# A change to a kernel

A Trainium2 kernel in raw Bass. Each change is traced through the code before it is run; then its result is given, and at the end why.

## The inputs

The reference program's inputs, by name, type and shape:

~~~text
x: float32 [4, 512, 256]
ctx_1024: float32 [4, 512, 256]
mask_SxS2_bk1: bool [512, 512]
L0_xattn_Wq: float32 [256, 256]
L0_xattn_bq: float32 [256]
L0_xattn_Wk: float32 [256, 256]
L0_xattn_bk: float32 [256]
L0_xattn_Wv: float32 [256, 256]
L0_xattn_bv: float32 [256]
L0_xattn_Wo: float32 [256, 256]
L0_xattn_bo: float32 [256]
L0_ffn_W1: float32 [8, 256, 1024]
L0_ffn_b1: float32 [8, 1024]
L0_ffn_W2: float32 [8, 1024, 256]
L0_ffn_b2: float32 [8, 256]
L0_ffn_Wr: float32 [256, 8]
L0_ffn_br: float32 [8]
L1_xattn_wq_w: float32 [256, 1024]
L1_xattn_wq_b: float32 [1024]
L1_xattn_wk_w: float32 [256, 1024]
L1_xattn_wk_b: float32 [1024]
L1_xattn_wv_w: float32 [256, 1024]
L1_xattn_wv_b: float32 [1024]
L1_xattn_mk: float32 [1, 128, 1024]
L1_xattn_mv: float32 [1, 128, 1024]
L1_xattn_wo_w: float32 [1024, 256]
L1_xattn_wo_b: float32 [256]
L1_ffn_qweights: int32 [6, 256, 256]
L1_ffn_scales: float32 [6, 256, 16]
L1_ffn_biases: float32 [6, 256]
L1_ffn_lora_a: float32 [6, 32, 256]
L1_ffn_lora_b: float32 [6, 256, 32]
L1_ffn_ln_gamma: float32 [3, 256]
L1_ffn_ln_beta: float32 [3, 256]
~~~

## The kernel

This version passes the check below. Parts that the changes do not touch are left out, as marked.

~~~python
from contextlib import ExitStack
import concourse.bass as bass
from concourse import mybir
F32 = mybir.dt.float32
F32R = mybir.dt.float32r
BF16 = mybir.dt.bfloat16
I32 = mybir.dt.int32
U32 = mybir.dt.uint32
U8 = mybir.dt.uint8
ALU = mybir.AluOpType
ACT = mybir.ActivationFunctionType
AX = mybir.AxisListType.X
P = 128
B, S, D = 4, 512, 256
NT = S // P
DC = D // P
N_TILES = B * NT
EPS = 1e-5
H0, DH0 = 16, 16
SLOT = 32
# ... lines 21 to 25 left out
H1, DK = 16, 64
MEM = P
PAIRS = H1 // 2
KT1 = NT + 1
NLIN, LR, GROUP = 6, 32, 16
E, FF = 8, 1024
FC = FF // P
CT = 256
TT = CT // P
TILES = B * S // CT + E - 1
# ... lines 36 to 45 stand in the diff
        if not isinstance(at, int) or at > 0:
            eng.wait_ge(self.sem, at)
    def wait_apart(self, eng, b, n, met, at):
        value = self.at(b, n)
        if not isinstance(value, int):
            value = eng.to_reg(value)
        eng.wait_ge(met, at)
        eng.wait_ge(self.sem, value)
def attention0(nc, x_all, A, held):
    with ExitStack() as ctx:
        def sb(name, shape, dt=F32):
            return ctx.enter_context(nc.sbuf_tensor("a0_" + name, shape, dt))
        def ps(name, shape, dt=F32):
            return ctx.enter_context(nc.psum_tensor("a0_" + name, shape, dt))
        def sem(name):
            return ctx.enter_context(nc.semaphore("a0_" + name))
        HALF = H0 // 2 * SLOT
        wq, wk = sb("wq", [P, DC, D]), sb("wk", [P, DC, D])
        wv = sb("wv", [P, DC, H0 * SLOT])
        wo = sb("wo", [P, NG0, D])
        bv = sb("bv", [P, H0 * SLOT])
        bo = sb("bo", [P, D])
        bqk = sb("bqk", [P, 2, 2])
# ... lines 69 to 83 left out
        full = sb("full", [P, 2, S])
        hi = sb("hi", [P, 2, S], F32R)
        lo = sb("lo", [P, 2, S], F32R)
# ... lines 87 to 93 left out
        recip = sb("recip", [P, S])
        o_norm = sb("o_norm", [P, NG0, S])
        p_s = ps("p_s", [P, 2, 2, S])
        p_m = ps("p_m", [P, 2, S])
        p_o = ps("p_o", [P, S])
# ... lines 99 to 106 left out
        PARTS = len(STEPS)
        N_MAX = G0 * NT
        def steps(g, j, ahead):
            for what in STEPS[j]:
                if what in ("query", "key") and (g % 2 or g and not ahead):
                    continue
                if what == "value" and g != 0:
                    continue
                if what == "rows" and (g != 1 or not ahead):
                    continue
                if what == "sums" and g == 0:
                    continue
                if what in ("maximum", "turn") and g + 1 >= NG0 and not ahead:
                    continue
                yield what
        FILLS = {"query": 1, "key": 1, "maximum": 1, "turn": 1, "value": 1, "rows": NT, "sums": 1}
        DVE_FILLS = {"maximum": 1, "value": 1, "rows": NT, "sums": 1}
        def fills(kinds, last_g=NG0 - 1):
            return sum(kinds.get(w, 0) for g in range(last_g + 1) for j in range(PARTS) for w in steps(g, j, True))
        BEFORE = NT + 2 + 2 + N_MAX + 1
        DVE_BEFORE = NT + 2 + N_MAX
        AT_END = 2 + 1 + NT
# ... lines 129 to 131 left out
        ctx_in = Count(sem("ctx_in"), 16)
        stats_done = Count(sem("stats_done"), 3)
        rstd_ready = Count(sem("rstd_ready"), 1)
        xn_ready = Count(sem("xn_ready"), 1)
        biased = Count(sem("biased"), 1)
        m_full = Count(sem("m_full"), fills(FILLS) + AT_END, BEFORE)
        m_free = Count(sem("m_free"), fills(DVE_FILLS) + AT_END, DVE_BEFORE)
        hi_ready = Count(sem("hi_ready"), 4)
        split_ready = Count(sem("split_ready"), 4)
        stacked = Count(sem("stacked"), 16 * 12)
        mx_ready = Count(sem("mx_ready"), NG0)
        nm_ready = Count(sem("nm_ready"), NG0)
        nm_in = Count(sem("nm_in"), 16 * NG0)
        s_full = Count(sem("s_full"), NG0 * PARTS)
        exp_done = Count(sem("exp_done"), NG0 * PARTS)
        pv_done = Count(sem("pv_done"), NG0 * NT)
        o_read = Count(sem("o_read"), NG0)
        norm_ready = Count(sem("norm_ready"), NG0)
        block = ctx.enter_context(nc.Block())
        class Fill:
            def __init__(self, start=0):
                self.n = start
            def bank(self):
                self.n += 1
                return p_m[:, (BEFORE + self.n - 1) % 2, :]
        @block.sync
        def _(sp):
# ... lines 159 to 183 left out
            def turn(b, ahead):
                for g in range(NG0):
                    if g % 2 == 0 and (ahead or g == 0):
                        stack(b, g // 2 + 1)
                    if ahead or g + 1 < NG0:
                        bring_maxima(b, g + 1)
                    if g == 0 and ahead:
                        m_full.wait(sp, b, fills(FILLS, 0))
                        sp.dma_start(ctx_t[:], A["ctx_t"][b + 1]).then_inc(ctx_in.sem, 16)
# ... lines 193 to 245 left out
            def read_output(b, g):
                pv_done.wait(act, b, NT * (g + 1))
                act.activation(o_norm[:, g, :], p_o[:], ACT.Copy).then_inc(o_read.sem, 1)
            def turn(b, ahead):
                fill = Fill()
                for g in range(NG0):
                    for j in range(PARTS):
                        heads = 0
                        for what in steps(g, j, ahead):
                            if what in ("query", "key"):
                                m = fill.bank()
                                m_full.wait(act, b, fill.n)
                                project(b, g // 2 + 1, ("query", "key").index(what), m)
                            elif what in FILLS:
                                for _ in range(FILLS[what]):
                                    fill.bank()
                            elif what == "score":
                                heads += 1
                                if heads == 2:
                                    exps(b, g, j)
                            elif what == "times_v" and j == 0 and g:
                                read_output(b, g - 1)
                read_output(b, NG0 - 1)
                norm_ready.wait(act, b, NG0)
# ... lines 270 to 309 left out
            def split(b, half, n):
                hi_ready.wait(dve, b, 2 * half + n + 1)
                if n == 0:
                    stacked.wait(dve, b, 16 * 6 * half)
                dve.tensor_tensor(lo[:, n, :], full[:, n, :], hi[:, n, :].bitcast(F32),
                                  ALU.subtract).then_inc(split_ready.sem, 1)
# ... lines 316 to 325 left out
            def normalize(b, fill, freed, g):
                m = fill.bank()
                if g:
                    norm_ready.wait(dve, b, g)
                m_full.wait(dve, b, fill.n)
                dve.reciprocal(recip[:], m).then_inc(m_free.sem, 1)
                m_free.wait(dve, b, freed)
                dve.tensor_tensor(o_norm[:, g, :], o_norm[:, g, :], recip[:], ALU.mult).then_inc(norm_ready.sem, 1)
# ... lines 334 to 404 left out
            class Banks(Fill):
                def __init__(self, b, start=0, freed=0):
                    super().__init__(start)
                    self.b, self.freed, self.readers = b, freed, []
                def free(self, count=m_free, n=None):
                    if len(self.readers) >= 2:
                        before, at = self.readers[-2]
                        before.wait(pe, self.b, at)
                    if n is None:
                        self.freed += 1
                        n = self.freed
                    self.readers.append((count, n))
                    return self.bank()
            def done(mm):
                mm.then_inc(m_full.sem, 1)
# ... lines 420 to 475 left out
            def times_v(b, g, kt):
                exp_done.wait(pe, b, PARTS * g + 2 * kt + 2)
                if kt == 0 and g:
                    o_read.wait(pe, b, g)
                for i in range(G0):
                    h = G0 * (g % 2) + i
                    mm = pe.matmul(p_o[SLOT * i:SLOT * (i + 1), :], v[:, g // 2, kt, SLOT * h:SLOT * (h + 1)],
                                   probs[:, (2 * kt + i // 2) % 4, i % 2, :], start=(kt == 0), stop=(kt == NT - 1))
                mm.then_inc(pv_done.sem, 1)
# ... lines 485 to 544 left out
def mixture(nc, x_all, A, held):
    with ExitStack() as ctx:
        def sb(name, shape, dt=F32):
            return ctx.enter_context(nc.sbuf_tensor("e_" + name, shape, dt))
        def ps(name, shape, dt=F32):
            return ctx.enter_context(nc.psum_tensor("e_" + name, shape, dt))
        def sem(name):
            return ctx.enter_context(nc.semaphore("e_" + name))
# ... lines 553 to 560 left out
        before = sb("before", [P, P])
# ... lines 562 to 575 left out
        total = sb("total", [P, N_TILES])
# ... lines 577 to 582 left out
        first = sb("first", [P, E])
# ... lines 584 to 586 left out
        rows = sb("rows", [P, RING, TT, D])
# ... lines 588 to 594 left out
        back = sb("back", [P, N_TILES, D])
# ... lines 596 to 601 left out
        stats_done, rstd_ready, xn_ready = sem("stats_done"), sem("rstd_ready"), sem("xn_ready")
# ... lines 603 to 616 left out
        scaled = sem("scaled")
# ... lines 618 to 716 left out
        def _(dve):
# ... lines 718 to 728 left out
            def scale_rows(u):
                dve.wait_ge(rstd_ready, u + 1)
                for t in range(NT * u, NT * (u + 1)):
                    last = dve.tensor_scalar(xn_all[:, t, :], x_all[:, t, :], mean_var[:, t, 0:1], rstd[:, t:t + 1],
# ... lines 733 to 856 left out
class Attention1Weights:
    HD = H1 * DK
    LOADS = 16 * 7
    def __init__(self, nc, ctx):
        def sb(name, shape):
            return ctx.enter_context(nc.sbuf_tensor("a1_" + name, shape, F32))
        self.wq, self.wk, self.wv = (sb(name, [P, DC, self.HD]) for name in ("wq", "wk", "wv"))
        self.wo = sb("wo", [P, PAIRS, D])
        self.bv = sb("bv", [P, self.HD])
        self.bo = sb("bo", [P, D])
        self.bqk = sb("bqk", [P, 2, PAIRS])
        self.loaded = ctx.enter_context(nc.semaphore("a1_weights_in"))
    def load(self, sp, A):
        for dst, src in ((self.bqk[:], A["L1_bqk"]), (self.wq[:], A["L1_wq"]), (self.wk[:], A["L1_wk"]),
                         (self.wv[:], A["L1_wv"]), (self.wo[:], A["L1_wo"]),
                         (self.bv[:], A["L1_bv"].partition_broadcast(P)),
                         (self.bo[:], A["L1_bo"].partition_broadcast(P))):
            sp.dma_start(dst, src).then_inc(self.loaded, 16)
def attention1(nc, x_all, A, held):
    with ExitStack() as ctx:
        def sb(name, shape, dt=F32):
            return ctx.enter_context(nc.sbuf_tensor("a1_" + name, shape, dt))
        def ps(name, shape, dt=F32):
            return ctx.enter_context(nc.psum_tensor("a1_" + name, shape, dt))
        def sem(name):
            return ctx.enter_context(nc.semaphore("a1_" + name))
        HD = H1 * DK
        ROWS = DK + 1
        HELD = 4
        BRING, RANK = 3, 2
        assert PAIRS % HELD == 0
        wq, wk, wv, wo, bv, bo, bqk = held.wq, held.wk, held.wv, held.wo, held.bv, held.bo, held.bqk
        ident = sb("ident", [P, P])
        ones = sb("ones", [P, DK])
        ctx_t = sb("ctx_t", [P, DC, S])
        xn_t = sb("xn_t", [P, DC, S])
        stats = sb("stats", [P, NT, 6])
# ... lines 894 to 900 stand in the diff
        k_hl = sb("k_hl", [P, 2 * HELD, S], F32R)
        q_lm = sb("q_lm", [ROWS, 2 * HELD, S], F32R)
        k_h1 = sb("k_h1", [ROWS, 2 * HELD, S], F32R)
        mem_hl = sb("mem_hl", [P, 2, PAIRS, MEM], F32R)
        mem_h1 = sb("mem_h1", [ROWS, 2, PAIRS, MEM], F32R)
        v = sb("v", [P, 2, NT, 2 * P])
        mem_v = sb("mem_v", [P, HD])
        probs = sb("probs", [P, KT1, 2, S])
        max_ctx = sb("max_ctx", [P, 2 * NT])
        max_mem = sb("max_mem", [P, 2 * NT])
# ... lines 911 to 916 stand in the diff
        p_m = ps("p_m", [P, 2, S])
# ... lines 918 to 977 stand in the diff
                sp.dma_start(dst, src).then_inc(loaded, 16)
            sp.wait_ge(prep, 3)
            for dst, part in ((mem_hl[0:DK], hi), (mem_hl[DK:P], lo), (mem_h1[0:DK], hi)):
                sp.dma_start(dst.rearrange("p i a n -> p i (a n)").bitcast(F32),
                             part[:].rearrange("p a n -> p (a n)").bitcast(F32)).then_inc(mem_in, 16)
            def stack(b, p):
                for n in range(2):
                    split_ready.wait(sp, b, 2 * p + n + 1)
                    parts = (((q_hh[0:DK], hi), (q_hh[DK:P], hi), (q_lm[0:DK], lo)),
                             ((k_hl[0:DK], hi), (k_hl[DK:P], lo), (k_h1[0:DK], hi)))[n]
                    for dst, part in parts:
                        sp.dma_start(dst[:, 2 * (p % HELD):2 * (p % HELD) + 2, :].bitcast(F32),
                                     part[:, n, :].bitcast(F32)).then_inc(stacked.sem, 16)
            def bring_maxima(b, p):
                nm_ready.wait(sp, b, p + 1)
                s = 2 * (p % HELD)
                sp.dma_start(q_lm[DK:ROWS, s:s + 2, :].bitcast(F32), neg_max[:].bitcast(F32))\
                  .then_inc(nm_in.sem, 16)
            def turn(b, ahead):
                for p in range(PAIRS):
                    if ahead or p + BRING < PAIRS:
                        stack(b, p + BRING)
                    if p == PAIRS - BRING - 1 and ahead:
                        m_full.wait(sp, b, fills(FILLS, p, 2))
                        sp.dma_start(ctx_t[:], A["ctx_t"][b + 1]).then_inc(ctx_in.sem, 16)
                    if ahead or p + RANK < PAIRS:
                        bring_maxima(b, p + RANK)
            sp.dma_start(ctx_t[:], A["ctx_t"][0]).then_inc(ctx_in.sem, 16)
            for p in range(BRING):
# ... lines 1007 to 1013 stand in the diff
        def _(pool):
            pool.memset(ident[:], 0.0)
            pool.memset(ones[:], 1.0)
            pool.memset(minus_half[:], -0.5)
            pool.memset(k_h1[:].bitcast(F32), 1.0)
# ... lines 1019 to 1023 left out
            def invert_deviation(b):
                stats_done.wait(pool, b, 3 + 3)
                pool.tensor_tensor(rstd[:], rstd[:], minus_half[:], ALU.pow).then_inc(rstd_ready.sem, 1)
            def bias(b):
                xn_ready.wait(pool, b, 1 + 1)
                xb = x_all[:, bass.ds((b + 1) * NT, NT), :]
                pool.tensor_tensor(xb, xb, bo[:].unsqueeze(1).broadcast_to([P, NT, D]), ALU.add)\
                    .then_inc(biased.sem, 1)
            def add_tile(b, p, kt):
                if kt > 1:
                    tile_added.wait(pool, b, NT * p + kt - 1)
                pv_done.wait(pool, b, KT1 * p + kt + 1)
                pool.tensor_tensor(probs[:, kt], probs[:, kt - 1], probs[:, kt], ALU.add)\
                    .then_inc(tile_added.sem, 1)
            def turn(b, ahead):
                for p in range(PAIRS):
                    if ahead and p == PAIRS - 5:
                        invert_deviation(b)
                    for kt in range(1, KT1):
                        add_tile(b, p, kt)
                    if ahead and p == PAIRS - 2:
# ... lines 1045 to 1051 stand in the diff
        def _(act):
            act.wait_ge(held.loaded, held.LOADS)
            act.wait_ge(mem_in, 16 * 3)
# ... lines 1055 to 1064 stand in the diff
                    tile_added.wait(act, b, NT * (p - 1) + kt + 1)
                elif p:
                    summed.wait(act, b, p)
# ... lines 1068 to 1080 stand in the diff
                                project(b, p + BRING, ("query", "key").index(what), m)
                            elif what in FILLS:
                                for _ in range(FILLS[what]):
                                    fill.bank()
                            elif what == "score":
# ... lines 1086 to 1104 stand in the diff
            dve.wait_ge(loaded, 16 * 2)
            dve.wait_ge(consts, 1)
# ... lines 1107 to 1112 stand in the diff
            dve.wait_ge(mem_in, 16 * 3)
            def begin_norm(b):
                xb = x_all[:, bass.ds((b + 1) * NT, NT), :]
                for t in range(NT):
                    last = dve.bn_stats(stats[:, t, :], xb[:, t, :])
                last.then_inc(stats_done.sem, 1)
                stats_done.wait_apart(dve, b, 3 + 1, prep, 3)
                for t in range(NT):
                    last = dve.bn_aggr(mean_var[:, t, :], stats[:, t, :])
                last.then_inc(stats_done.sem, 1)
                stats_done.wait(dve, b, 3 + 2)
                dve.tensor_scalar(rstd[:], mean_var[:, :, 1], EPS, None, ALU.add).then_inc(stats_done.sem, 1)
            def end_norm(b):
                xb = x_all[:, bass.ds((b + 1) * NT, NT), :]
                rstd_ready.wait(dve, b, 1 + 1)
                for t in range(NT):
                    last = dve.tensor_scalar(xn[:, t, :], xb[:, t, :], mean_var[:, t, 0:1], rstd[:, t:t + 1],
                                             ALU.subtract, ALU.mult)
                last.then_inc(xn_ready.sem, 1)
            def turned_rows(b, fill):
                for t in range(NT):
                    m = fill.bank()
                    m_full.wait(dve, b, fill.n)
                    dve.tensor_copy(xn_t[:, :, P * t:P * (t + 1)],
                                    m[:, 0:D].rearrange("p (c n) -> p c n", c=DC)).then_inc(m_free.sem, 1)
            def values(b, fill, group, half):
                m = fill.bank()
                m_full.wait(dve, b, fill.n)
# ... lines 1141 to 1152 stand in the diff
                head, t = i // (NT + 1), i % (NT + 1)
                if t < NT:
                    dve.tensor_reduce(max_ctx[:, NT * head + t:NT * head + t + 1], m, AX, ALU.max)\
                       .then_inc(m_free.sem, 1)
                else:
                    dve.tensor_reduce(max_mem[:, NT * head:NT * (head + 1)],
                                      m.rearrange("p (t n) -> p t n", n=MEM), AX, ALU.max)\
                       .then_inc(m_free.sem, 1)
            def join_maxima(b, done):
                m_free.wait(dve, b, done)
                dve.tensor_tensor(mx[:], max_ctx[:], max_mem[:], ALU.max).then_inc(mx_ready.sem, 1)
            def turn_maxima(b, fill, p):
                m = fill.bank()
                m_full.wait(dve, b, fill.n)
                nm_in.wait(dve, b, 16 * p)
# ... lines 1168 to 1190 stand in the diff
                                if i == PER_MAX:
                                    join_maxima(b, freed)
                            elif what == "turn":
                                turn_maxima(b, fill, p + RANK)
                            elif what == "value":
                                values(b, fill, p // 2 + 1, half)
# ... lines 1197 to 1242 stand in the diff
                    super().__init__(start)
                    self.b, self.freed, self.readers = b, freed, []
                def free(self, count=m_free, n=None):
                    if len(self.readers) >= 2:
                        before, at = self.readers[-2]
                        before.wait(pe, self.b, at)
                    if n is None:
                        self.freed += 1
                        n = self.freed
                    self.readers.append((count, n))
                    return self.bank()
            def done(mm):
                mm.then_inc(m_full.sem, 1)
            def turn_rows(b, banks):
                xn_ready.wait(pe, b, 1 + 1)
                for t in range(NT):
                    m = banks.free()
                    for c in range(DC):
# ... lines 1261 to 1267 stand in the diff
                    else:
                        ctx_in.wait(pe, b, 16 + 16)
                w, src = ((wq, xn_t), (wk, ctx_t))[n]
                at = P * (p % PAIRS)
                for c in range(DC):
                    mm = pe.matmul(m, w[:, c, at:at + P], src[:, c, :], start=(c == 0), stop=(c == DC - 1))
                done(mm)
            def values(b, banks, group, half):
                m = banks.free()
# ... lines 1277 to 1282 left out
                done(mm)
            def maximum(b, banks, p, i):
                head, t = i // (NT + 1), i % (NT + 1)
                s = 2 * (p % HELD) + head
                m = banks.free()
                if i == 0:
                    stacked.wait(pe, b, 16 * 6 * (p + 1))
                if t < NT:
                    done(pe.matmul(m, q_hh[:, s, P * t:P * (t + 1)], k_hl[:, s, :], start=True, stop=True))
                else:
# ... lines 1293 to 1295 left out
                    done(mm)
            def turn_maxima(b, banks, p):
                m = banks.free(nm_ready, p + 1)
                mx_ready.wait(pe, b, p + 1)
                done(pe.transpose(m[0:2 * NT, 0:P], mx[:], ident[:]))
            def score(b, p, kt, i):
                n = KT1 * p + kt
                if kt == 0 and i == 0:
                    nm_in.wait(pe, b, 16 * (p + 1))
                if n >= 2 and i == 0:
                    exp_done.wait(pe, b, n - 1)
                s = 2 * (p % HELD) + i
                if kt < NT:
                    first, second = (t[:, s, P * kt:P * (kt + 1)] for t in (k_hl, k_h1))
                else:
                    first, second = (t[:, i, p, :] for t in (mem_hl, mem_h1))
                pe.matmul(p_s[:, n % 2, i, :], first, q_hh[:, s, :], start=True, stop=False)
                mm = pe.matmul(p_s[:, n % 2, i, :], second, q_lm[:, s, :], start=False, stop=True)
                if i == 1:
# ... lines 1315 to 1346 stand in the diff
                                maximum(b, banks, p + RANK, i)
                                i += 1
                            elif what == "turn":
                                turn_maxima(b, banks, p + RANK)
                            elif what == "score":
                                score(b, p, kt, head)
# ... lines 1353 to 1379 stand in the diff
                    project(-1, banks, PAIRS + p, n)
            for half in range(2):
                values(-1, banks, 4, half)
            for p in range(RANK):
# ... lines 1384 to 1392 stand in the diff
            return ctx.enter_context(nc.sbuf_tensor("f1_" + name, shape, dt))
        def ps(name, shape, dt=F32):
            return ctx.enter_context(nc.psum_tensor("f1_" + name, shape, dt))
        def sem(name):
            return ctx.enter_context(nc.semaphore("f1_" + name))
        BLOCKS = NLIN // 2
        quant = sb("quant", [P, NLIN, DC, D], I32)
        scale = sb("scale", [P, NLIN, DC, D])
        lora_a, lora_b = sb("lora_a", [LR, NLIN, D]), sb("lora_b", [LR, NLIN, D])
        w = sb("w", [P, NLIN, DC, D])
        bias = sb("bias", [P, NLIN, D])
# ... lines 1404 to 1419 left out
        stats_done, rstd_ready = sem("stats_done"), sem("rstd_ready")
        h_ready, y_ready = sem("h_ready"), sem("y_ready")
        t_full, t_read, lin_full, lin_read = sem("t_full"), sem("t_read"), sem("lin_full"), sem("lin_read")
        biased, joined, stored = sem("biased"), sem("joined"), sem("stored")
# ... lines 1424 to 1468 left out
        def _(act):
            act.wait_ge(loaded, LOADS)
            for k, (blk, second, u) in enumerate(STEPS):
                act.wait_ge(t_full, k + 1)
                for c in range(DC):
                    if second:
                        last = act.activation(y_t[:, u, c, :], p_t[:, k % 2, c, :], ACT.Gelu,
                                              bias=beta[:, blk, c:c + 1], scale=gamma[:, blk, c:c + 1])
                    else:
                        last = act.activation(h_t[:, u, c, :], p_t[:, k % 2, c, :], ACT.Copy)
                last.then_inc(t_read, 1)
        @block.vector
        def _(dve):
            def measure(blk, u, src):
                n = 3 * norms_before(blk, u)
                for t in range(NT):
                    last = dve.bn_stats(stats[:, u, t, :], src[:, t, :])
                last.then_inc(stats_done, 1)
                dve.wait_ge(stats_done, n + 1)
                for t in range(NT):
                    last = dve.bn_aggr(mean_var[:, u, t, :], stats[:, u, t, :])
# ... lines 1490 to 1492 left out
            def scale_rows(blk, u, src, dst, ready):
                dve.wait_ge(rstd_ready, norms_before(blk, u) + 1)
                for t in range(NT):
                    last = dve.tensor_scalar(dst[:, t, :], src[:, t, :], mean_var[:, u, t, 0:1],
# ... lines 1497 to 1535 left out
        def _(pe):
# ... lines 1537 to 1545 left out
            def turn(k):
                blk, second, u = STEPS[k]
                src = (h, y)[second]
                if second:
                    pe.wait_ge(y_ready, B * blk + u + 1)
                elif blk == 0:
                    pe.wait_ge(h_ready, u + 1)
                else:
                    pe.wait_ge(lin_read, k - B + 1)
                if k >= 2:
                    pe.wait_ge(t_read, k - 1)
                for t in range(NT):
                    for c in range(DC):
                        mm = pe.transpose(p_t[:, k % 2, c, P * t:P * (t + 1)], src[:, u, t, P * c:P * (c + 1)], ident[:])
                mm.then_inc(t_full, 1)
# ... lines 1561 to 1580 left out
        x_all = ctx.enter_context(nc.sbuf_tensor("x_all", [P, N_TILES, D], F32))
# ... lines 1582 to 1605 left out
    wo = np.zeros((H0, SLOT, D), np.float32)
# ... lines 1607 to 1656 left out
~~~

## The check

Each version is built for the chip and then run in the instruction-level simulator with its race detector on. The run must end, and the outputs must be finite and agree with the reference within bounds. A version can fail by a data race, a semaphore race, a deadlock, NaN or inf, wrong values, a read of memory that it has not written, or a refusal by the build. The simulator fills memory that was never written with NaN and refuses most reads of bytes that still belong to an earlier tile.

## Change 1, to the kernel above

~~~diff
--- before.py
+++ after.py
@@ -36,10 +36,10 @@
 RING = 3
 assert TILES % RING == 0
 class Count:
-    def __init__(self, sem, per, before=0):
-        self.sem, self.per, self.before = sem, per, before
+    def __init__(self, sem, per, before=0, first=0):
+        self.sem, self.per, self.before, self.first = sem, per, before, first
     def at(self, b, n):
-        assert isinstance(b, int) or self.before + n > 0
+        assert isinstance(b, int) or self.first * self.per + self.before + n > 0
         return b * self.per + (self.before + n)
     def wait(self, eng, b, n):
         at = self.at(b, n)
@@ -894,7 +894,6 @@
         mean_var = sb("mean_var", [P, NT, 2])
         rstd = sb("rstd", [P, NT])
         minus_half = sb("minus_half", [P, NT])
-        full = sb("full", [P, 2, S])
         hi = sb("hi", [P, 2, S], F32R)
         lo = sb("lo", [P, 2, S], F32R)
         q_hh = sb("q_hh", [P, 2 * HELD, S], F32R)
@@ -911,6 +910,7 @@
         mx = sb("mx", [P, 2 * NT])
         neg_max = sb("neg_max", [2 * NT, P], F32R)
         recip = sb("recip", [P, S])
+        o_raw = sb("o_raw", [P, 2, S])
         o_norm = sb("o_norm", [P, PAIRS, S])
         xn = o_norm[:, PAIRS - 2:PAIRS, :].rearrange("p a (t d) -> p (a t) d", d=D)
         p_s = ps("p_s", [P, 2, 2, S])
@@ -918,60 +918,65 @@
         p_o = ps("p_o", [P, S])
         p_sum = ps("p_sum", [P, S])
         STEPS = (("query", "score", "score", "key", "times_v"),
-                 ("score", "score", "value", "maximum", "maximum", "times_v", "maximum"),
-                 ("maximum", "score", "score", "maximum", "value", "times_v", "maximum"),
-                 ("maximum", "score", "score", "maximum", "times_v", "maximum", "rows"),
-                 ("maximum", "total", "score", "score", "times_v", "turn"))
+                 ("out", "score", "score", "value", "maximum", "maximum", "times_v", "maximum"),
+                 ("out", "maximum", "score", "score", "maximum", "value", "times_v", "maximum"),
+                 ("out", "maximum", "score", "score", "maximum", "times_v", "maximum", "rows"),
+                 ("out", "maximum", "total", "score", "turn", "score", "times_v"))
         PER_MAX = 2 * (NT + 1)
-        def steps(p, kt, ahead):
+        def steps(p, kt, ahead, behind):
             for what in STEPS[kt]:
                 if what == "value" and (p % 2 or p == PAIRS - 2 and not ahead):
                     continue
                 if what == "rows" and (p != PAIRS - 4 or not ahead):
                     continue
+                if what == "out" and (p != 1 or not behind):
+                    continue
                 if not ahead and (what in ("query", "key") and p + BRING >= PAIRS
                                   or what in ("maximum", "turn") and p + RANK >= PAIRS):
                     continue
                 yield what
-        FILLS = {"query": 1, "key": 1, "maximum": 1, "turn": 1, "value": 1, "rows": NT}
-        DVE_FILLS = {"maximum": 1, "value": 1, "rows": NT}
+        FILLS = {"query": 1, "key": 1, "maximum": 1, "turn": 1, "value": 1, "rows": NT, "out": 1}
+        DVE_FILLS = {"maximum": 1, "value": 1, "rows": NT, "out": 1}
         def fills(kinds, last_p=PAIRS - 1, last_kt=KT1 - 1):
             return sum(kinds.get(w, 0) for p in range(last_p + 1) for kt in range(KT1)
-                       if p < last_p or kt <= last_kt for w in steps(p, kt, True))
+                       if p < last_p or kt <= last_kt for w in steps(p, kt, True, True))
         BEFORE = NT + 2 * BRING + 2 + RANK * (PER_MAX + 1)
         DVE_BEFORE = NT + 2 + RANK * PER_MAX
-        PER = fills(FILLS) + NT
+        PER = fills(FILLS)
+        FIRST = NT
+        BASE, DVE_BASE = BEFORE - FIRST, DVE_BEFORE - FIRST
         assert PER % 2 == 0
         loaded, filled_s, consts, prep = sem("loaded"), sem("filled"), sem("consts"), sem("prep")
         mem_in = sem("mem_in")
-        ctx_in = Count(sem("ctx_in"), 16)
-        stats_done = Count(sem("stats_done"), 3)
-        rstd_ready = Count(sem("rstd_ready"), 1)
-        xn_ready = Count(sem("xn_ready"), 1)
-        biased = Count(sem("biased"), 1)
-        m_full = Count(sem("m_full"), PER, BEFORE)
-        m_free = Count(sem("m_free"), fills(DVE_FILLS) + NT, DVE_BEFORE)
-        hi_ready = Count(sem("hi_ready"), 2 * PAIRS)
-        split_ready = Count(sem("split_ready"), 2 * PAIRS)
-        stacked = Count(sem("stacked"), 16 * 6 * PAIRS)
-        mx_ready = Count(sem("mx_ready"), PAIRS)
-        nm_ready = Count(sem("nm_ready"), PAIRS)
-        nm_in = Count(sem("nm_in"), 16 * PAIRS)
-        s_full = Count(sem("s_full"), KT1 * PAIRS)
-        exp_done = Count(sem("exp_done"), KT1 * PAIRS)
-        pv_done = Count(sem("pv_done"), KT1 * PAIRS)
-        tile_added = Count(sem("tile_added"), NT * PAIRS)
-        summed = Count(sem("summed"), PAIRS)
-        o_read = Count(sem("o_read"), PAIRS)
-        sum_read = Count(sem("sum_read"), PAIRS)
-        norm_ready = Count(sem("norm_ready"), PAIRS)
+        ctx_in = Count(sem("ctx_in"), 16, first=1)
+        stats_done = Count(sem("stats_done"), 3, first=1)
+        rstd_ready = Count(sem("rstd_ready"), 1, first=1)
+        xn_ready = Count(sem("xn_ready"), 1, first=1)
+        biased = Count(sem("biased"), 1, first=1)
+        m_full = Count(sem("m_full"), PER, BASE, first=1)
+        m_free = Count(sem("m_free"), fills(DVE_FILLS), DVE_BASE, first=1)
+        scaled = sem("scaled")
+        hi_ready = Count(sem("hi_ready"), 2 * PAIRS, first=1)
+        split_ready = Count(sem("split_ready"), 2 * PAIRS, first=1)
+        stacked = Count(sem("stacked"), 16 * 6 * PAIRS, first=1)
+        mx_ready = Count(sem("mx_ready"), PAIRS, first=1)
+        nm_ready = Count(sem("nm_ready"), PAIRS, first=1)
+        nm_in = Count(sem("nm_in"), 16 * PAIRS, first=1)
+        s_full = Count(sem("s_full"), KT1 * PAIRS, first=1)
+        exp_done = Count(sem("exp_done"), KT1 * PAIRS, first=1)
+        pv_done = Count(sem("pv_done"), KT1 * PAIRS, first=1)
+        tile_added = Count(sem("tile_added"), NT * PAIRS, first=1)
+        summed = Count(sem("summed"), PAIRS, first=1)
+        o_read = Count(sem("o_read"), PAIRS, first=1)
+        sum_read = Count(sem("sum_read"), PAIRS, first=1)
+        norm_ready = Count(sem("norm_ready"), PAIRS, first=1)
         block = ctx.enter_context(nc.Block())
         class Fill:
             def __init__(self, start=0):
                 self.n = start
             def bank(self):
                 self.n += 1
-                return p_m[:, (BEFORE + self.n - 1) % 2, :]
+                return p_m[:, (BASE + self.n - 1) % 2, :]
         @block.sync
         def _(sp):
             for dst, src in ((xn_t[:].rearrange("p c n -> p (c n)"), A["L1_mk"]), (mem_v[:], A["L1_mv"])):
@@ -1007,7 +1012,8 @@
                 stack(-1, PAIRS + p)
             for p in range(RANK):
                 bring_maxima(-1, PAIRS + p)
-            with sp.Fori(0, B - 1) as b:
+            turn(0, True)
+            with sp.Fori(1, B - 1) as b:
                 turn(b, True)
             turn(B - 1, False)
         @block.gpsimd
@@ -1045,7 +1051,8 @@
                         bias(b)
             invert_deviation(-1)
             bias(-1)
-            with pool.Fori(0, B - 1) as b:
+            turn(0, True)
+            with pool.Fori(1, B - 1) as b:
                 turn(b, True)
             turn(B - 1, False)
         @block.scalar
@@ -1055,10 +1062,8 @@
             def project(b, p, n, m):
                 split_ready.wait(act, b, 2 * p + n - 1)
                 stacked.wait(act, b, 16 * 6 * p)
-                for dst in (full, hi):
-                    last = act.activation(dst[:, n, :], m, ACT.Identity, bias=bqk[:, n, p % PAIRS:p % PAIRS + 1],
-                                          scale=(DK ** -0.5, 1.0)[n])
-                last.then_inc(hi_ready.sem, 1)
+                act.activation(hi[:, n, :], m, ACT.Identity, bias=bqk[:, n, p % PAIRS:p % PAIRS + 1])\
+                   .then_inc(hi_ready.sem, 1)
             def exps(b, p, kt):
                 s_full.wait(act, b, KT1 * p + kt + 1)
                 if p and kt < NT:
@@ -1068,13 +1073,14 @@
                 act.activation(probs[:, kt, :, :], p_s[:, (KT1 * p + kt) % 2, :, :], ACT.Exp).then_inc(exp_done.sem, 1)
             def read_output(b, p):
                 pv_done.wait(act, b, KT1 * (p + 1))
-                act.activation(o_norm[:, p, :], p_o[:], ACT.Copy).then_inc(o_read.sem, 1)
-            def turn(b, ahead):
-                fill = Fill()
+                norm_ready.wait(act, b, p - 1)
+                act.activation(o_raw[:, p % 2, :], p_o[:], ACT.Copy).then_inc(o_read.sem, 1)
+            def turn(b, ahead, behind):
+                fill = Fill(0 if behind else FIRST)
                 for p in range(PAIRS):
                     for kt in range(KT1):
                         heads = 0
-                        for what in steps(p, kt, ahead):
+                        for what in steps(p, kt, ahead, behind):
                             if what in ("query", "key"):
                                 m = fill.bank()
                                 m_full.wait(act, b, fill.n)
@@ -1086,19 +1092,20 @@
                                 heads += 1
                                 if heads == 2:
                                     exps(b, p, kt)
-                            elif what == "times_v" and kt == 0 and p:
+                            elif what == "times_v" and kt == 0 and (p or behind):
                                 read_output(b, p - 1)
-                read_output(b, PAIRS - 1)
-                norm_ready.wait(act, b, PAIRS)
-            fill = Fill(PER - BEFORE + NT)
+                if not ahead:
+                    read_output(b, PAIRS - 1)
+            fill = Fill(PER - BASE + NT)
             for p in range(BRING):
                 for n in range(2):
                     m = fill.bank()
                     m_full.wait(act, -1, fill.n)
                     project(-1, PAIRS + p, n, m)
-            with act.Fori(0, B - 1) as b:
-                turn(b, True)
-            turn(B - 1, False)
+            turn(0, True, False)
+            with act.Fori(1, B - 1) as b:
+                turn(b, True, True)
+            turn(B - 1, False, True)
         @block.vector
         def _(dve):
             dve.wait_ge(held.loaded, held.LOADS)
@@ -1107,6 +1114,7 @@
             mem_keys = xn_t[:].rearrange("p c n -> p (c n)")
             flat = lambda t: t[:].rearrange("p c n -> p (c n)")
             dve.tensor_scalar(bqk[:, 0, :], bqk[:, 0, :], DK ** -0.5, None, ALU.mult).then_inc(prep, 1)
+            dve.tensor_scalar(wq[:], wq[:], DK ** -0.5, None, ALU.mult).then_inc(scaled, 1)
             dve.tensor_copy(flat(hi), mem_keys).then_inc(prep, 1)
             dve.wait_ge(prep, 2)
             dve.tensor_tensor(flat(lo), mem_keys, flat(hi).bitcast(F32), ALU.subtract).then_inc(prep, 1)
@@ -1141,12 +1149,13 @@
                 cols = bv[:, 2 * P * (group % 4):2 * P * (group % 4 + 1)]
                 dve.tensor_tensor(v[:, group % 2, 2 * half:2 * half + 2, :], m.rearrange("p (t d) -> p t d", t=2),
                                   cols.unsqueeze(1).broadcast_to([P, 2, 2 * P]), ALU.add).then_inc(m_free.sem, 1)
-            def split(b, p, n):
+            def split(b, p, n, m):
                 hi_ready.wait(dve, b, 2 * p + n + 1)
                 if n == 0:
                     stacked.wait(dve, b, 16 * 6 * p)
-                dve.tensor_tensor(lo[:, n, :], full[:, n, :], hi[:, n, :].bitcast(F32),
-                                  ALU.subtract).then_inc(split_ready.sem, 1)
+                dve.scalar_tensor_tensor(out=lo[:, n, :], in0=m, scalar=bqk[:, n, p % PAIRS:p % PAIRS + 1],
+                                         in1=hi[:, n, :].bitcast(F32), op0=ALU.add, op1=ALU.subtract)\
+                   .then_inc(split_ready.sem, 1)
             def maximum(b, fill, i):
                 m = fill.bank()
                 m_full.wait(dve, b, fill.n)
@@ -1168,23 +1177,31 @@
                 dve.tensor_scalar(neg_max[:], m[0:2 * NT, 0:P], -1.0, None, ALU.mult)\
                    .then_inc(nm_ready.sem, 1)
             def normalize(b, p):
-                if p:
-                    norm_ready.wait(dve, b, p)
+                norm_ready.wait(dve, b, p)
                 summed.wait(dve, b, p + 1)
                 dve.reciprocal(recip[:], p_sum[:]).then_inc(sum_read.sem, 1)
                 sum_read.wait(dve, b, p + 1)
                 o_read.wait(dve, b, p + 1)
-                dve.tensor_tensor(o_norm[:, p, :], o_norm[:, p, :], recip[:], ALU.mult).then_inc(norm_ready.sem, 1)
-            def turn(b, ahead):
-                fill = Fill()
-                freed = 0
+                dve.tensor_tensor(o_norm[:, p % PAIRS, :], o_raw[:, p % 2, :], recip[:], ALU.mult).then_inc(norm_ready.sem, 1)
+            def add_output(b, fill, t, back):
+                m = fill.bank()
+                if t == 0:
+                    biased.wait(dve, b, 1 - back)
+                m_full.wait(dve, b, fill.n)
+                xb = x_all[:, bass.ds((b - back) * NT, NT), :]
+                dve.tensor_tensor(xb[:, t, :], xb[:, t, :], m[:, 0:D], ALU.add).then_inc(m_free.sem, 1)
+            def turn(b, ahead, behind):
+                fill = Fill(0 if behind else FIRST)
+                freed = 0 if behind else FIRST
                 for p in range(PAIRS):
                     i = half = 0
                     for kt in range(KT1):
-                        for what in steps(p, kt, ahead):
+                        for what in steps(p, kt, ahead, behind):
                             freed += DVE_FILLS.get(what, 0)
-                            if what == "times_v" and kt == 4 and p:
+                            if what == "times_v" and kt == 4 and (p or behind):
                                 normalize(b, p - 1)
+                            elif what == "out":
+                                add_output(b, fill, kt - 1, 1)
                             elif what == "maximum":
                                 maximum(b, fill, i)
                                 i += 1
@@ -1197,46 +1214,41 @@
                                 half += 1
                             elif what == "rows":
                                 turned_rows(b, fill)
-                            elif what in FILLS:
-                                fill.bank()
-                        if kt == 0 and (ahead or p + BRING < PAIRS):
-                            for n in range(2):
-                                split(b, p + BRING, n)
+                            elif what in ("query", "key"):
+                                split(b, p + BRING, ("query", "key").index(what), fill.bank())
                     if ahead and p == PAIRS - 6:
                         begin_norm(b)
                     if ahead and p == PAIRS - 5:
                         end_norm(b)
-                normalize(b, PAIRS - 1)
-                xb = x_all[:, bass.ds(b * NT, NT), :]
-                biased.wait(dve, b, 1)
-                for t in range(NT):
-                    m = fill.bank()
-                    m_full.wait(dve, b, fill.n)
-                    dve.tensor_tensor(xb[:, t, :], xb[:, t, :], m[:, 0:D], ALU.add).then_inc(m_free.sem, 1)
-            fill = Fill(PER - BEFORE)
+                if not ahead:
+                    normalize(b, PAIRS - 1)
+                    for t in range(NT):
+                        add_output(b, fill, t, 0)
+            fill = Fill(PER - BASE)
             begin_norm(-1)
             end_norm(-1)
             turned_rows(-1, fill)
             for p in range(BRING):
                 for n in range(2):
-                    fill.bank()
-                    split(-1, PAIRS + p, n)
+                    split(-1, PAIRS + p, n, fill.bank())
             for half in range(2):
                 values(-1, fill, 4, half)
             for p in range(RANK):
                 for i in range(PER_MAX):
                     maximum(-1, fill, i)
-                join_maxima(-1, m_free.per - (RANK - 1 - p) * PER_MAX)
+                join_maxima(-1, m_free.per - DVE_BASE + DVE_BEFORE - (RANK - 1 - p) * PER_MAX)
                 turn_maxima(-1, fill, PAIRS + p)
-            with dve.Fori(0, B - 1) as b:
-                turn(b, True)
-            turn(B - 1, False)
+            turn(0, True, False)
+            with dve.Fori(1, B - 1) as b:
+                turn(b, True, True)
+            turn(B - 1, False, True)
         @block.tensor
         def _(pe):
             pe.wait_ge(held.loaded, held.LOADS)
             pe.wait_ge(loaded, 16 * 2)
             pe.wait_ge(consts, 1)
             pe.wait_ge(prep, 3)
+            pe.wait_ge(scaled, 1)
             pe.wait_ge(mem_in, 16 * 3)
             class Banks(Fill):
                 def __init__(self, b, start=0, freed=0):
@@ -1261,7 +1273,7 @@
                         mm = pe.transpose(m[:, c * P:(c + 1) * P], xn[:, t, c * P:(c + 1) * P], ident[:])
                     done(mm)
             def project(b, banks, p, n):
-                m = banks.free(hi_ready, 2 * p + n + 1)
+                m = banks.free(split_ready, 2 * p + n + 1)
                 if p == PAIRS:
                     if n == 0:
                         m_free.wait(pe, b, banks.freed)
@@ -1315,32 +1327,39 @@
                     mm.then_inc(s_full.sem, 1)
             def times_v(b, p, kt):
                 exp_done.wait(pe, b, KT1 * p + kt + 1)
-                if kt == 0 and p:
+                if kt == 0:
                     o_read.wait(pe, b, p)
                 for i in range(2):
                     if kt < NT:
                         vh = v[:, p // 2 % 2, kt, P * (p % 2) + DK * i:P * (p % 2) + DK * (i + 1)]
                     else:
-                        vh = mem_v[:, P * p + DK * i:P * p + DK * (i + 1)]
+                        vh = mem_v[:, P * (p % PAIRS) + DK * i:P * (p % PAIRS) + DK * (i + 1)]
                     mm = pe.matmul(p_o[DK * i:DK * (i + 1), :], vh, probs[:, kt, i, :],
                                    start=(kt == 0), stop=(kt == KT1 - 1))
                 mm.then_inc(pv_done.sem, 1)
             def total(b, p):
                 tile_added.wait(pe, b, NT * (p + 1))
-                if p:
-                    sum_read.wait(pe, b, p)
+                sum_read.wait(pe, b, p)
                 for i in range(2):
                     mm = pe.matmul(p_sum[DK * i:DK * (i + 1), :], ones[:], probs[:, NT, i, :], start=True, stop=True)
                 mm.then_inc(summed.sem, 1)
-            def turn(b, ahead):
-                m_free.wait(pe, b, 0)
+            def project_out(b, banks, t):
+                m = banks.free()
+                if t == 0:
+                    norm_ready.wait(pe, b, 0)
+                for p in range(PAIRS):
+                    mm = pe.matmul(m[:, 0:D], o_norm[:, p, P * t:P * (t + 1)], wo[:, p, :],
+                                   start=(p == 0), stop=(p == PAIRS - 1))
+                done(mm)
+            def turn(b, ahead, behind):
                 nm_ready.wait(pe, b, RANK)
-                banks = Banks(b)
+                banks = Banks(b) if behind else Banks(b, FIRST, FIRST)
+                m_free.wait(pe, b, banks.freed)
                 for p in range(PAIRS):
                     i = half = 0
                     for kt in range(KT1):
                         head = 0
-                        for what in steps(p, kt, ahead):
+                        for what in steps(p, kt, ahead, behind):
                             if what in ("query", "key"):
                                 project(b, banks, p + BRING, ("query", "key").index(what))
                             elif what == "maximum":
@@ -1353,27 +1372,24 @@
                                 head += 1
                             elif what == "times_v" and kt:
                                 times_v(b, p, kt - 1)
-                            elif what == "times_v" and p:
+                            elif what == "times_v" and (p or behind):
                                 times_v(b, p - 1, KT1 - 1)
                             elif what == "value":
                                 values(b, banks, p // 2 + 1, half)
                                 half += 1
-                            elif what == "total" and p:
+                            elif what == "total" and (p or behind):
                                 total(b, p - 1)
+                            elif what == "out":
+                                project_out(b, banks, kt - 1)
                             elif what == "rows":
                                 turn_rows(b, banks)
-                times_v(b, PAIRS - 1, KT1 - 1)
-                total(b, PAIRS - 1)
-                for t in range(NT):
-                    m = banks.free()
-                    if t == 0:
-                        norm_ready.wait(pe, b, PAIRS)
-                    for p in range(PAIRS):
-                        mm = pe.matmul(m[:, 0:D], o_norm[:, p, P * t:P * (t + 1)], wo[:, p, :],
-                                       start=(p == 0), stop=(p == PAIRS - 1))
-                    done(mm)
+                if not ahead:
+                    times_v(b, PAIRS - 1, KT1 - 1)
+                    total(b, PAIRS - 1)
+                    for t in range(NT):
+                        project_out(b + 1, banks, t)
                 assert not ahead or (banks.n == m_full.per and banks.freed == m_free.per)
-            banks = Banks(-1, m_full.per - BEFORE, m_free.per - DVE_BEFORE)
+            banks = Banks(-1, m_full.per - BASE, m_free.per - DVE_BASE)
             turn_rows(-1, banks)
             for p in range(BRING):
                 for n in range(2):
@@ -1384,9 +1400,10 @@
                 for i in range(PER_MAX):
                     maximum(-1, banks, PAIRS + p, i)
                 turn_maxima(-1, banks, PAIRS + p)
-            with pe.Fori(0, B - 1) as b:
-                turn(b, True)
-            turn(B - 1, False)
+            turn(0, True, False)
+            with pe.Fori(1, B - 1) as b:
+                turn(b, True, True)
+            turn(B - 1, False, True)
 def feed_forward1(nc, x_all, A, held):
     with ExitStack() as ctx:
         def sb(name, shape, dt=F32):
~~~

### Trace

1. The hunks, in order.
- `Count` gains `first`; only the assertion in `at` uses it.
- SBUF: `full` [P,2,S] is dropped and `o_raw` [P,2,S] is added, the same size.
- `STEPS` gains "out" at kt 1 to 4, and "turn" moves. `steps` takes `behind`. `PER`, `FIRST`, `BASE` and `DVE_BASE` change, and so do all the Counts. `scaled` is new.
- SP and Pool: turn 0 is peeled and the loop runs from 1.
- ACT: `project` writes only `hi`. `read_output` writes `o_raw[:, p % 2]` and runs in the next turn for p = -1. The closing `norm_ready.wait(act, b, PAIRS)` is removed.
- DVE: `wq` is scaled, `split` reads the PSUM bank, `normalize` moves from `o_raw` to `o_norm`, and `add_output` comes one turn late.
- PE: it waits on `scaled`. Bank release goes by `split_ready`. `times_v`, `total` and `project_out` of the last pair move into the next turn.

2. Fill counts. Does turn 0, which has no "out", keep the numbering? `PER = fills(FILLS)` includes four "out", as the old `+ NT` did. Turn 0 starts at `FIRST` = 4 and `BASE` = BEFORE - 4, so its first fill counts BEFORE + 1 and its last has n = PER. The bank is `(BASE + n - 1) % 2` with PER even, so the alternation is unbroken. The SP wait `fills(FILLS, p, 2)` at p = 4 counts the four outs, matching the start at 4. The numbering holds.

3. Waits with negative n. In turn 1, `read_output(1, -1)` waits for pv_done 40 and norm_ready 8 - 2 = 6. `total(1, -1)` waits for tile_added 32 and sum_read 7. `times_v(1, -1, 4)` waits for exp_done 40. In turn 0 a target of -1 or 0 is an integer not above 0 and is skipped. `Count.at` has 1*per + n > 0 in every loop use. No assertion fires.

4. The new `split`: `in0=m` is PSUM, `in1` is `hi` in SBUF, and the scalar is a [P,1] SBUF operand. The Trainium skill's PSUM page allows VectorE one tensor input from PSUM, and this has one. ACT reads the same bank for `hi`, but `hi_ready.wait(dve, b, 2 * p + n + 1)` puts the DVE read after it. PE takes the bank back after `split_ready`, which follows both. `wq` is scaled once on DVE, and `pe.wait_ge(scaled, 1)` precedes every projection; `bqk[:, 0]` is scaled too. The values agree with the old `scale`.

5. `o_raw`: pair 7 uses slot 1, last used by pair 5. `read_output` waits for norm_ready 6, which is pair 5 normalized. `p_o`: `times_v(1, 0, 0)` waits for o_read 8, pair 7 read. Both close.

6. `o_norm` and its alias `xn` (pairs 6 and 7). In turn 1 `normalize(1, -1)` runs at p = 0, kt = 4 and writes `o_norm[:, 7]`. `project_out` at p = 1 waits for norm_ready 8. `add_output` at p = 1, kt 1 to 4 waits for `m_full`, and only then does DVE reach `normalize(1, 0)` at kt = 4 ("times_v" stands after "out") and `end_norm` after p = 3. No overwrite is early.

7. `p_s`: `score` skips its exp_done wait for n = 0 and 1. In turn 1 n = 0 writes slot 0, last read by exp n = 38. PE had already waited for exp_done 39 in `times_v(0, 7, 3)`. n = 1 follows `times_v(1, -1, 4)`, which waited for exp_done 40. PE order and those waits cover both.

8. `probs` across turns. The old ACT turn ended with `norm_ready.wait(act, b, PAIRS)`, which implied that pair 7's sums and all its tile additions were finished. That wait is gone. Does `exps` have a substitute? It reads:
`s_full.wait(act, b, KT1 * p + kt + 1)`
`if p and kt < NT:` `tile_added.wait(act, b, NT * (p - 1) + kt + 1)`
`elif p:` `summed.wait(act, b, p)`.
For p = 0 both branches are false in turn 1 as well. The change did not turn `p` into `p or behind` here, although it did so in other places.

9. The writes: `exps(1, 0, kt)` writes `probs[:, kt, :, :]` for kt 0 to 4. Pending Pool work of pair 7, turn 0, is `add_tile(0, 7, kt)`, kt 1 to 4, each `tensor_tensor(probs[:, kt], probs[:, kt - 1], probs[:, kt], ALU.add)`. So `exps(1, 0, 0)` needs addition 1 (tile_added 29) finished, and `exps(1, 0, 3)` needs addition 4 (tile_added 32).

10. Is there an indirect order? ACT's last wait in turn 0, pair 7 is `summed` 7, pair 6. Its s_full 41 comes from `score(1, 0, 0)`. Before that PE has waited for exp_done 39, nm_ready, m_free and nm_in. PE's matmul order shows that `times_v(0, 7, 3)` has read `probs`, but that is only the PE reader. PE asks for tile_added 32 only in `total(1, -1)` at p = 0, kt = 4. DVE's last `normalize` in turn 0 is pair 6, which reaches tile_added 28. SP waits for split_ready, m_full and nm_ready, with no tile_added. DVE's wait for `rstd_ready` reaches Pool only at p = 3, and `bias` comes at p = 6, before these additions. No chain reaches tile_added 29 to 32.

11. By hand for kt = 3: `add_tile(0, 7, 4)` starts after pv_done 40, from `times_v(1, -1, 4)`, which PE issues in turn 1 at p = 0, kt = 0. `exps(1, 0, 3)` needs only s_full 44. `read_output(1, -1)` gives ACT pv_done 40, the start condition of the addition and not its end. Between the Pool read of `probs[:, 3]` and the ACT write of the same bytes nothing stands. The same holds for `probs[:, 0]` to `probs[:, 2]`, where Pool also writes slots 1 and 2.

12. kt = 4: PE runs `total(1, -1)` before `score(1, 0, 4)`, and `total` waits for tile_added 32. Matmuls complete in order by the Trainium skill's TensorE page, so s_full 45 covers that slot. Only slots 0 to 3 are open.

13. Could a deadlock come first? At kt = 0 PE issues the query; ACT makes `hi`, DVE splits, and ACT's key waits for that split. `times_v(1, -1, 4)` needs exp 39, which ACT has queued earlier. The "out" fills need norm_ready 8, produced at p = 0, kt = 4 from `summed` and `read_output`, both earlier. No cycle appears.

14. Ranking: the one fault is the missing order between Pool's additions for the last pair and ACT's exponentials for pair 0 of the next turn. It is first met in turn 1 and repeats in turns 2 and 3. Numbers may come out right if Pool is quick, but the pair is unordered on every schedule. The forecast is a report from the race detector on `probs`.

Verdict before the run: it fails with a data race (chance of passing: 4 in 100).

### Result

The version failed with a data race.

~~~text
RaceCondition: Single-core race (core 0)
WRITE(a1_probs) without proper synchronization with prior op READ(a1_probs) which is Pool instruction #124, but this WRITE is only synchronized with Pool instructions through #122.
Prior Instruction I-4118 :  PL TensorTensor wait:S[a1_pv_done]>=37 out=[dt.float32@a1_probs_set+1024:[[5120, 128], [1, 1024]]] in=[dt.float32@a1_probs_set:[[5120, 128], [1, 1024]], dt.float32@a1_probs_set+1024:[[5120, 128], [1, 1024]]] op=AluOpType.add  update:S[a1_tile_added]++1
Current Instruction I-4695 : ACT Activation wait:S[a1_s_full]>=R[Activation_tmp_4692] out=[dt.float32@a1_probs_set:[[5120, 128], [1, 1024]]] in=[dt.float32@a1_p_s_set:[[2048, 128], [1, 1024]], 0, 1, 0] func=ActivationFunctionType.Exp  update:S[a1_exp_done]++1
~~~

## Trying a fix

Steps 8 to 11 found this. `pv_done` 37 is `add_tile(0, 7, 1)`, reading `probs` slots 0 and 1; the ACT write at offset 0 is `exps(1, 0, 0)`. It needs `tile_added` 29, as step 9 says. Removing the `p` guards supplies that wait.

~~~diff
--- before.py
+++ after.py
@@ -1067,7 +1067,7 @@
             def exps(b, p, kt):
                 s_full.wait(act, b, KT1 * p + kt + 1)
-                if p and kt < NT:
+                if kt < NT:
                     tile_added.wait(act, b, NT * (p - 1) + kt + 1)
-                elif p:
+                else:
                     summed.wait(act, b, p)
                 act.activation(probs[:, kt, :, :], p_s[:, (KT1 * p + kt) % 2, :, :], ACT.Exp).then_inc(exp_done.sem, 1)
~~~

In later turns pair 0 waits for `tile_added` 29 to 32 and `summed` 8; in turn 0 the targets are -3 to 0 and are skipped. The new risk is a deadlock, but `times_v(1, -1, 4)` needs only `exp_done` 40, and `total(1, -1)` stands before `score(1, 0, 4)`, as for later pairs. A fault hidden behind the first race, in the left-out lines, remains possible. Chance of passing: 85 in 100.

The patched version passed the check.

The run confirms the cure: the race is gone and nothing showed behind it; the patched version was not run on a chip. "In later turns pair 0 waits for `tile_added` 29 to 32 and `summed` 8" is true of turn 1 alone: turn 2 waits for 61 to 64 and 16. The patch gives up the overlap that was the race. The `summed` wait repeats an order that step 12 found.

## Why change 1 failed

Before the change, `norm_ready.wait(act, b, PAIRS)` at the end of the ACT turn protected these lines: norm_ready 8 implied summed 8, and so tile_added 32. The rule, from the code, is that the next write of a slot must be ordered, directly or through other waits, after every pending use of its old bytes, here Pool's additions. The Trainium skill's architecture page says engines run in parallel and synchronize only through semaphores, so on a chip a late addition could read new exponentials and spoil pair 7's denominator (not run).

The trace in hindsight. The forecast before the first run was right, and by the real cause: steps 8 to 10 decided it, and the message names the slot 0 case of step 9.

Step 13 is false in one place. "ACT's key waits for that split": the key waits at `2 * p + n - 1`, which for pair 3 in turn 1 is 16 + 6 = 22, while that query split makes 23. Its "exp 39" holds as the number of an exponential counted from 0, as step 7 counts them; the wait itself is for `exp_done` 40.

The pass of the patched version bears out, for the simulator, the trace's findings on numbering, `p_s`, `o_raw`, `o_norm` and deadlock. The trace named no second fault, and the run showed none.

To carry over. When the tail of one loop turn is moved into the next and a closing wait is removed, list every buffer that wait protected. Then check each `if p` guard on a first-trip wait against the previous turn's pending readers and writers, not only the guards the change rewrote; an order through other engines' waits is enough, as step 12 shows.
